# A change to a kernel

A Trainium2 kernel in raw Bass. Each change is traced through the code before it is run; then its result is given, and at the end why.

## The inputs

From the reference program:

~~~python
kernel_name = 'mk_vit_tower_d1_tok_img4096_r4_6351e1'
~~~

The reference program's inputs, by name, type and shape:

~~~text
x: float32 [32, 128, 64, 2]
L0_tok_log_dt: float32 [128]
L0_tok_B: float32 [128, 64, 2]
L0_tok_inv_A_real: float32 [128, 64]
L0_tok_A_imag: float32 [128, 64]
L0_attn_weight: float32 [1024, 1024]
L0_attn_bias: float32 [1024]
L0_ffn_W: float32 [1024, 1024]
L0_ffn_b: float32 [1024]
L0_ffn_A: float32 [4, 8, 1024]
L0_ffn_Bm: float32 [4, 1024, 8]
L0_ffn_Wr: float32 [4, 1024]
~~~

## The kernel

This version passes the check below. Parts that the changes do not touch are left out, as marked.

~~~python
from contextlib import ExitStack
from math import factorial, log, pi
import concourse.bass as bass
from concourse import mybir
F32 = mybir.dt.float32
F32R = mybir.dt.float32r
F16 = mybir.dt.float16
BF16 = mybir.dt.bfloat16
U32 = mybir.dt.uint32
ALU = mybir.AluOpType
ACT = mybir.ActivationFunctionType
AX = mybir.AxisListType
P = 128
C, H, N = 32, 128, 64
L = 1024
E, R = 4, 8
ER = E * R
G = ER + E
KB = L // P
HT = 8
TT = HT * C
TILES = H // HT
SUB = TT // P
HS = P // C
KL = 3 * ER + 2
HALF = L // 2
# ... lines 27 to 38 left out
EXPS = 14
NOT_SIGN = 0x7FFFFFFF
EXPONENT = 0x7F800000
# ... lines 42 to 47 stand in the diff
        return
    engine.wait_ge(semaphore, value)
def program(nc, x, log_dt, B, inv_A_real, A_imag, attn_w, attn_b, ffn_w, ffn_b, lora_a, lora_b,
            gate_w, out):
    with ExitStack() as ctx:
        def sb(name, shape, dt=F32):
            return ctx.enter_context(nc.sbuf_tensor(name, shape, dt))
        def sem(name):
            return ctx.enter_context(nc.semaphore(name))
        wa_hi = sb("wa_hi", [P, KB, L], F16)
        wa_lo = sb("wa_lo", [P, KB, L], F16)
        wf_hi = sb("wf_hi", [P, KB, L], F16)
        wf_lo = sb("wf_lo", [P, KB, L], F16)
        wg_hi = sb("wg_hi", [P, KB, G], F16)
        wg_lo = sb("wg_lo", [P, KB, G], F16)
        lb = sb("lb", [KL, L], F32R)
        ident = sb("ident", [P, P])
# ... lines 65 to 80 left out
        scale = sb("scale", [P, 2])
        unscale = sb("unscale", [P, 2])
# ... lines 83 to 85 left out
        decay = sb("decay", [P, HT, P])
# ... lines 87 to 93 left out
        h2_tok = sb("h2_tok", [P, SUB, L])
        xn = sb("xn", [P, L])
        x2 = sb("x2", [P, SUB, L])
        result = sb("result", [P, SUB, L])
# ... lines 98 to 104 left out
        lora_t = sb("lora_t", [KL, P], F32R)
# ... lines 106 to 108 left out
        turn, u = turn_u[:, 0, :, :], turn_u[:, 1, :, :]
# ... lines 110 to 114 left out
        def x2_part(i, part):
            return x2[:, i, :].bitcast(F16).rearrange("p (s k t) -> p s k t", s=2, k=KB)[:, part, :, :]
        ps_g1 = ctx.enter_context(nc.psum_tensor("ps_g1", [P, 2, HALF], F32))
        ps_g2 = ctx.enter_context(nc.psum_tensor("ps_g2", [P, 2, HALF], F32))
        ps_a = ctx.enter_context(nc.psum_tensor("ps_a", [P, 2, HALF], F32))
        ps_x = ctx.enter_context(nc.psum_tensor("ps_x", [P, HALF], F32))
        ps_p = ctx.enter_context(nc.psum_tensor("ps_p", [P, HALF], F32))
        def whole(ps):
            return ps[:, :, :].rearrange("p a b -> p (a b)")
# ... lines 124 to 128 left out
        s_fill = sem("fills_ready")
        s_pre_act = sem("prologue_act_done")
        s_pre_dve = sem("prologue_dve_done")
        s_pre_pe = sem("prologue_pe_done")
        s_q = sem("q_copied")
        s_wload = [sem(f"weight_block_loaded_{n}") for n in range(2 * KB)]
        s_wg = sem("lora_a_loaded")
# ... lines 136 to 145 stand in the diff
        s_wg_lo = sem("lora_a_lo_done")
        s_lb = sem("lora_b_loaded")
        s_lbn = sem("lora_b_split")
# ... lines 149 to 152 left out
        s_xt_sb = sem("x_transposed_copied")
        s_phase = sem("phase_ready")
        s_arg = sem("exponent_ready")
        s_quarter = sem("quarter_turn_added")
        s_round = sem("whole_turns_ready")
        s_frac = sem("turn_fractions_ready")
# ... lines 159 to 164 stand in the diff
        s_htok = sem("h_by_token_ready")
        s_nm1, s_nm2 = sem("minus_mean1_ready"), sem("minus_mean2_ready")
        s_ssq1, s_ssq2 = sem("square_sum1_ready"), sem("square_sum2_ready")
# ... lines 168 to 170 left out
        s_xn1, s_xn2 = sem("normalised1_ready"), sem("normalised2_ready")
        s_hi1, s_hi2 = sem("x1_hi_ready"), sem("x2_hi_ready")
        s_lo1, s_lo2 = sem("x1_lo_ready"), sem("x2_lo_ready")
        s_x1, s_x2 = sem("x1_transposed"), sem("x2_transposed")
        s_g1 = sem("attn_product_done")
        s_h2 = sem("h2_ready")
        s_proj = sem("projections_done")
        s_soft = sem("softmax_step_done")
        s_gexp = sem("gate_exponentials_ready")
        s_lora_t = sem("lora_transposed")
        s_lora_sb = sem("lora_transposed_copied")
# ... lines 182 to 187 stand in the diff
        ffn_rows = ffn_w.rearrange("(j p) i -> j p i", p=P)
        attn_slots = [h2_tok[:, 0, :], h2_tok[:, 1, :], xn[:, :], x2[:, 0, :], x2[:, 1, :], result[:, 0, :],
                      result[:, 1, :], spare[:, :]]
        wg_rows = spare[0:G, :]
# ... lines 192 to 203 stand in the diff
                "m_im": m_im[:, :, :].rearrange("p a b -> p (a b)")}
        used = dict.fromkeys(area, 0)
        def scratch(where, *shape):
# ... lines 207 to 229 left out
        ph, ph_k = scratch("x1_tok", NA, N), scratch("x1", NA, N)
        sc = turn_u[:, :, :, :].rearrange("p s a b -> p s (a b)")[:, :, 0:NA * N]\
            .rearrange("p s (a n) -> p s a n", n=N)
        cs, sn = sc[:, 0, :, :], sc[:, 1, :, :]
# ... lines 234 to 243 left out
        def columns(T, i):
            return bass.ds(T * HT + HS * i, HS)
        block = ctx.enter_context(nc.Block())
        @block.sync
        def _(sp):
            for dst, src in ((ldt, log_dt.rearrange("(h a) -> h a", a=1)), (ia, inv_A_real), (ai, A_imag),
                             (bb, B)):
                sp.dma_start(dst, src).then_inc(s_small, 16)
            def load_x(T):
                at_least(sp, s_xt, T)
# ... lines 254 to 269 stand in the diff
                sp.dma_start_transpose(x1_part(0), by_token(x1_tok[:, :], 0)).then_inc(s_x1, 16)
                sp.wait_ge(s_lo1, 2 * t + i + 1)
                sp.dma_start_transpose(x1_part(1), by_token(x1_tok[:, :], 1)).then_inc(s_x1, 16)
            def turn_x2(t, i):
                at_least(sp, s_g2, 2 * t + i - 1)
                sp.wait_ge(s_hi2, 2 * t + i + 1)
                sp.dma_start_transpose(x2_part(i, 0), by_token(x2_tok, 0)).then_inc(s_x2, 16)
                sp.wait_ge(s_lo2, 2 * t + i + 1)
# ... lines 278 to 288 stand in the diff
            for j in range(KB):
                sp.dma_start(lbm[:, j, :].rearrange("p (e r) -> p e r", e=E),
# ... lines 291 to 308 stand in the diff
                for i in range(SUB):
                    store(t - 1, i)
                    if i == 0 and t + 2 < TILES:
                        load_x(t + 2)
# ... lines 313 to 322 stand in the diff
                pe.wait_ge(s_x, 64 * T + 64)
                at_least(pe, s_xt_sb, T)
                for part in range(2):
                    for i in range(SUB):
                        rows = x_raw[:, i, :, :].rearrange("p d (n r) -> p r (d n)", r=2)[:, part, :]
                        mm = pe.transpose(ps_x[:, part * TT + i * P:part * TT + (i + 1) * P], rows,
# ... lines 329 to 335 stand in the diff
                    for q in range(HS):
# ... lines 337 to 354 stand in the diff
                x2_hi, x2_lo = x2_part(i, 0), x2_part(i, 1)
                for k in range(KB):
                    pe.matmul(ps_p[:, 0:G], x2_hi[:, k, :], wg_hi[:, k, :], start=k == 0, stop=False)
                    pe.matmul(ps_p[:, 0:G], x2_hi[:, k, :], wg_lo[:, k, :], start=False, stop=False)
                    mm = pe.matmul(ps_p[:, 0:G], x2_lo[:, k, :], wg_hi[:, k, :], start=False, stop=k == KB - 1)
                mm.then_inc(s_proj, 1)
            def ffn_part(t, i, ks):
                if 0 in ks:
                    at_least(pe, s_result, 2 * t + i)
                x2_hi, x2_lo = x2_part(i, 0), x2_part(i, 1)
                for k in ks:
                    for xs, ws in ((x2_hi, wf_hi), (x2_hi, wf_lo), (x2_lo, wf_hi)):
                        for o in range(2):
                            pe.matmul(ps_g2[:, o, :], xs[:, k, :], ws[:, k, o * HALF:(o + 1) * HALF],
                                      start=k == 0 and xs is x2_hi and ws is wf_hi, stop=False)
            def turn_lora(t, i):
                pe.wait_ge(s_soft, 6 * (2 * t + i) + 6)
                pe.transpose(ps_p[0:KL, P:2 * P], lora_split[:, :].bitcast(F32), ident[:, :])\
                    .then_inc(s_lora_t, 1)
            def ffn_end(t, i):
                pe.wait_ge(s_lora_sb, 2 * t + i + 1)
                for o in range(2):
                    mm = pe.matmul(ps_g2[:, o, :], lora_t[:, :], lb[:, o * HALF:(o + 1) * HALF],
                                   start=False, stop=True)
                mm.then_inc(s_g2, 1)
            def turn_lora_a():
                pe.wait_ge(s_wg, 32)
                for k in range(KB):
                    mm = pe.transpose(ps_p[:, k * G:(k + 1) * G], wg_rows[:, k * P:(k + 1) * P], ident[0:G, 0:G])
                mm.then_inc(s_wg_t, 1)
            def turn_lora_b():
                pe.wait_ge(s_lbn, 3)
                for o in range(2):
                    for j in range(4):
                        mm = pe.transpose(ps_g2[0:KL, o, j * P:(j + 1) * P], lbn[:, 4 * o + j, :].bitcast(F32),
# ... lines 390 to 424 stand in the diff
            def step(t, i):
                b = before(t, i)
                s4(*after(t, i))
                attn(t, i)
                project(*b)
                ffn_part(*b, range(0, 6))
                turn_lora(*b)
                ffn_part(*b, range(6, KB))
                ffn_end(*b)
            with pe.Fori(1, TILES - 1) as t:
                turn_x(t + 1)
                step(t, 0)
                step(t, 1)
            t = TILES - 1
            step(t, 0)
            attn(t, 1)
            project(t, 0)
            ffn_part(t, 0, range(0, 6))
            turn_lora(t, 0)
# ... lines 444 to 453 stand in the diff
                act.wait_ge(s_xt, T + 1)
                at_least(act, s_terms, 4 * T)
                act.activation(x_t[:, :, :].rearrange("p a b -> p (a b)"), ps_x[:, :], ACT.Copy)\
                    .then_inc(s_xt_sb, 1)
            def first_phases():
                act.wait_ge(s_pre_act, 6)
                for k in range(HT):
# ... lines 461 to 471 stand in the diff
                    .then_inc(s_quarter, 1)
            def decays(T):
                act.wait_ge(s_arg, T)
                act.activation(decay[:, :, :], decay[:, :, :], ACT.Exp).then_inc(s_decay, 1)
            def sines(T):
                act.wait_ge(s_frac, T + 1)
                act.activation(turn[:, :, :], turn[:, :, :], ACT.Sin, scale=-BELOW_TWO_PI).then_inc(s_sin, 1)
                act.preload_act_table_set("natural_log_exp_and_others")
            def square_1(T, i, rows=2 * KB + 1):
                act.wait_ge(s_nm1, 2 * T + i + 1)
                act.wait_ge(s_wsum, rows)
                act.activation(junk[:, :], whole(ps_a), ACT.Square, bias=stat_1[:, 1:2],
# ... lines 484 to 488 left out
            def rstd_guess(T, i, stat, ready, log, done):
                act.wait_ge(ready, 2 * T + i + 1)
                act.activation(stat[:, 3:4], stat[:, 2:3], ACT.Ln, bias=eps[:, :], scale=1 / L).then_inc(log, 1)
                act.wait_ge(log, 2 * T + i + 1)
                act.activation(stat[:, 4:5], stat[:, 3:4], ACT.Exp, scale=-0.5).then_inc(done, 1)
            def high_1(T, i):
                act.wait_ge(s_xn1, 2 * T + i + 1)
                at_least(act, s_x1, 32 * (2 * T + i))
                act.activation(by_token(x1_tok[:, :], 0), y[:, :], ACT.Copy).then_inc(s_hi1, 1)
            def high_2(t, i):
                act.wait_ge(s_xn2, 2 * t + i + 1)
                at_least(act, s_x2, 32 * (2 * t + i))
                act.activation(by_token(x2_tok, 0), xn[:, :], ACT.Copy).then_inc(s_hi2, 1)
            def gate_exp(t, i):
                act.wait_ge(s_soft, 6 * (2 * t + i) + 2)
                act.activation(gates[:, :], ps_p[:, ER:G], ACT.Exp, scale=unscale[:, 1:2], bias=stat_g[:, 1:2],
                               accum_out=stat_g[:, 2:3]).then_inc(s_gexp, 1)
            def row_sum(n, order):
                at_least(act, s_wsum, order)
                if n == 2 * KB:
                    act.wait_ge(s_wg, 32)
                    act.activation(junk[0:G, :], wg_rows, ACT.Abs, accum_out=f_sum[0:G, KB:KB + 1])\
                        .then_inc(s_wsum, 1)
                    return
# ... lines 513 to 590 stand in the diff
            square_2(0, 1)
            rstd_guess(0, 1, stat_2, s_ssq2, s_log2, s_y2)
            gate_exp(0, 0)
            high_2(0, 1)
            def step(t, i, waves):
# ... lines 596 to 598 left out
                if waves:
                    quarters(t + 1)
                    decays(t + 1)
                high_1(*n)
                if waves:
                    sines(t + 1)
# ... lines 605 to 608 left out
            with act.Fori(1, TILES - 1) as t:
                copy_x(t + 1)
                step(t, 0, True)
                step(t, 1, False)
            t = TILES - 1
            step(t, 0, False)
            square_2(t, 1)
            rstd_guess(t, 1, stat_2, s_ssq2, s_log2, s_y2)
# ... lines 617 to 622 stand in the diff
            pool.wait_ge(s_wall, 1)
            pool.affine_select(out=ident[:, :], in_=ident[:, :], compare_op=ALU.not_equal, fill=1.0, base=0,
# ... lines 625 to 629 left out
            def wave(dst, z, T):
                return pool.tensor_tensor(dst[:, :, :],
                                          z[:, bass.ds(T * HT, HT)].unsqueeze(2).broadcast_to((P, HT, P)),
                                          steps_b[:, :].unsqueeze(1).broadcast_to((P, HT, P)), ALU.mult)
            def waves(T):
                pool.wait_ge(s_frac, T)
                wave(phase, z_turn, T).then_inc(s_phase, 1)
                pool.wait_ge(s_u, T)
                wave(decay, z_re, T).then_inc(s_arg, 1)
# ... lines 639 to 650 left out
        def _(dve):
            done = [0]
            def link(op, *args, **kwargs):
                at_least(dve, s_pre_dve, done[0])
                done[0] += 1
                op(*args, **kwargs).then_inc(s_pre_dve, 1)
# ... lines 657 to 662 left out
            last.then_inc(s_fill, 1)
            dve.wait_ge(s_fill, 1)
# ... lines 665 to 712 left out
            dve.wait_ge(s_pre_act, 2)
            link(dve.scalar_tensor_tensor, out=em, in0=ex, scalar=1.0, in1=th, op0=ALU.add, op1=ALU.mult)
            dve.wait_ge(s_pre_act, 5)
# ... lines 716 to 725 left out
            for dst, part in ((wa, 0), (wb, 1)):
                tt(dst.rearrange("p s a n -> p (s a) n"), w2.rearrange("p s a n -> p (s a) n"),
                   g[:, part:part + 1, :].broadcast_to((P, 2 * KB, N)), ALU.mult)
            tt(qn[:, :, 0:N], wa[:, 0, :, :], wb[:, 1, :, :], ALU.subtract)
            link(dve.scalar_tensor_tensor, out=qn[:, :, N:2 * N], in0=wa[:, 1, :, :], scalar=-1.0,
                                          in1=wb[:, 0, :, :], op0=ALU.mult, op1=ALU.subtract)
            tt(qn[:, :, 2 * N:3 * N], wb[:, 1, :, :], wa[:, 0, :, :], ALU.subtract)
            assert done[0] == PRE
            def round_turns(T):
                dve.wait_ge(s_quarter, T + 1)
                dve.tensor_scalar(turn[:, :, :], phase[:, :, :], MAGIC, MAGIC, ALU.add, ALU.subtract)\
                    .then_inc(s_round, 1)
                dve.wait_ge(s_round, T + 1)
                dve.tensor_tensor(turn[:, :, :], turn[:, :, :], phase[:, :, :], ALU.subtract).then_inc(s_frac, 1)
            def make_u(T):
                dve.wait_ge(s_sin, T + 1)
# ... lines 742 to 747 stand in the diff
                at_least(dve, s_s4, J - 1)
                for part, dst in enumerate((m[:, i, :, :], m_im[:, :, :])):
                    c = x_t[:, part, i * P:(i + 1) * P].rearrange("p (h c) -> p h c", h=HS)\
                        .unsqueeze(2).broadcast_to((P, HS, KB, C))
                    f = (q1, q2)[part][:, :, columns(T, i)].rearrange("p a h -> p h a")\
                        .unsqueeze(3).broadcast_to((P, HS, KB, C))
                    if isinstance(T, int) and J == 0:
                        dve.wait_ge(s_q, part + 1)
                    dve.tensor_tensor(dst.rearrange("p h (a c) -> p h a c", a=KB), c, f, ALU.mult)\
                        .then_inc(s_terms, 1)
                dve.wait_ge(s_terms, 2 * J + 2)
                dve.tensor_tensor(m[:, i, :, :], m[:, i, :, :], m_im[:, :, :], ALU.add).then_inc(s_m, 1)
            def keep_h(T, i):
                J = 2 * T + i
                dve.wait_ge(s_s4, J + 1)
                dve.scalar_tensor_tensor(out=h_tok[:, i, :], in0=whole(ps_a), scalar=1.0, in1=bias_bc[:, :],
                                         op0=ALU.mult, op1=ALU.add, accum_out=stat_1[:, 0:1]).then_inc(s_htok, 1)
# ... lines 765 to 767 left out
            def newton(J, stat, guess, step_done):
                dve.wait_ge(guess, J + 1)
                dve.tensor_scalar(stat[:, 5:6], stat[:, 2:3], 1 / L, EPS, ALU.mult, ALU.add).then_inc(step_done, 1)
# ... lines 771 to 779 left out
            def normalise_1(T, i):
# ... lines 781 to 783 left out
                dve.tensor_scalar(y[:, :], whole(ps_a), stat_1[:, 1:2], stat_1[:, 7:8],
                                  ALU.add, ALU.mult).then_inc(s_xn1, 1)
# ... lines 786 to 790 left out
            def keep_h2(t, i):
                j = 2 * t + i
                dve.wait_ge(s_g1, j + 1)
                at_least(dve, s_result, j - 1)
                dve.scalar_tensor_tensor(out=h2_tok[:, i, :], in0=whole(ps_g1), scalar=unscale[:, 0:1],
                                         in1=h_tok[:, i, :], op0=ALU.mult, op1=ALU.add,
                                         accum_out=stat_2[:, 0:1]).then_inc(s_h2, 1)
                dve.wait_ge(s_h2, j + 1)
                dve.tensor_scalar(stat_2[:, 1:2], stat_2[:, 0:1], -1 / L, None, ALU.mult).then_inc(s_nm2, 1)
            def normalise_2(t, i):
                j = 2 * t + i
                newton(j, stat_2, s_y2, s_nw2)
                at_least(dve, s_lo2, j)
                dve.tensor_scalar(xn[:, :], h2_tok[:, i, :], stat_2[:, 1:2], stat_2[:, 7:8], ALU.add, ALU.mult)\
                    .then_inc(s_xn2, 1)
            def low_2(t, i):
                dve.wait_ge(s_hi2, 2 * t + i + 1)
                at_least(dve, s_x2, 32 * (2 * t + i))
                dve.tensor_tensor(by_token(x2_tok, 1), xn[:, :], by_token(x2_tok, 0), ALU.subtract)\
                    .then_inc(s_lo2, 1)
            def gate_begin(t, i):
                k = 6 * (2 * t + i)
                dve.wait_ge(s_proj, 2 * t + i + 1)
                dve.tensor_reduce(stat_g[:, 0:1], ps_p[:, ER:G], AX.X, ALU.max).then_inc(s_soft, 1)
# ... lines 815 to 817 left out
            def gate_end(t, i):
# ... lines 819 to 828 left out
                at_least(dve, s_lora_t, 2 * t + i)
# ... lines 830 to 832 left out
                dve.tensor_tensor(lora_split[:, 2 * ER:3 * ER], lora[:, :],
                                  lora_split[:, 0:ER].bitcast(F32), ALU.subtract).then_inc(s_soft, 1)
            def copy_lora(t, i):
                dve.wait_ge(s_lora_t, 2 * t + i + 1)
                at_least(dve, s_g2, 2 * t + i)
# ... lines 838 to 844 stand in the diff
                dve.wait_ge(s_wsum, count)
                dve.tensor_reduce(top[:, k, 0:1], sums[:, :], AX.X, ALU.max).then_inc(s_top, 1)
            def split_scales(k):
                pw, sc, un = power[:, k:k + 1], scale[:, k:k + 1], unscale[:, k:k + 1]
                dve.wait_ge(s_wall, k + 2)
                dve.tensor_scalar(pw, top[:, k, 1:2], 1e-30, None, ALU.max).then_inc(s_power, 1)
                dve.wait_ge(s_power, 5 * k + 1)
                dve.tensor_scalar(pw.bitcast(U32), pw.bitcast(U32), EXPONENT, None, ALU.bitwise_and)\
                    .then_inc(s_power, 1)
                dve.wait_ge(s_power, 5 * k + 2)
                dve.reciprocal(sc, pw).then_inc(s_power, 1)
                dve.wait_ge(s_power, 5 * k + 3)
# ... lines 857 to 868 stand in the diff
                dve.tensor_scalar(lbb, lbb, bias_stat[:, 1:2], None, ALU.subtract).then_inc(s_lbn, 1)
                dve.wait_ge(s_lbn, 1)
                dve.tensor_copy(lbn[:, :, 0:ER], lbm)
                dve.tensor_copy(lbn[:, :, 2 * ER:3 * ER], lbm)
                dve.tensor_copy(lbn[:, :, KL - 2:KL - 1], lbb.unsqueeze(2)).then_inc(s_lbn, 1)
                dve.wait_ge(s_lbn, 2)
                dve.tensor_tensor(lbn[:, :, ER:2 * ER], lbm, lbn[:, :, 0:ER].bitcast(F32), ALU.subtract)
                dve.tensor_tensor(lbn[:, :, KL - 1:KL], lbb.unsqueeze(2), lbn[:, :, KL - 2:KL - 1].bitcast(F32),
# ... lines 877 to 883 stand in the diff
            split_scales(0)
# ... lines 885 to 920 stand in the diff
            low_1(1, 0)
            keep_h2(0, 1)
            gate_begin(0, 0)
            normalise_2(0, 1)
            gate_end(0, 0)
            copy_lora(0, 0)
            low_2(0, 1)
            def step(t, i, following, waves):
                n, b = after(t, i), before(t, i)
                finish(t - 1, i)
                keep_h(*n)
                if following:
                    make_m(t + 1, i)
# ... lines 934 to 945 left out
            with dve.Fori(1, TILES - 1) as t:
                step(t, 0, True, True)
                step(t, 1, True, False)
            t = TILES - 1
            step(t, 0, False, False)
            finish(t - 1, 1)
            keep_h2(t, 1)
            gate_begin(t, 0)
            normalise_2(t, 1)
            gate_end(t, 0)
            low_2(t, 1)
            copy_lora(t, 0)
            finish(t, 0)
# ... lines 959 to 965 stand in the diff
    import numpy as np
    import concourse.bacc as bacc
# ... lines 968 to 974 left out
    args.append(nc.dram_tensor("out", (C, H, L), F32, kind="ExternalOutput").ap())
    program(nc, *args)
    result = run_bass_kernel_spmd(nc, [arrays], core_ids=[0])
    return result.results[0]["out"]
~~~

## The check

Each version is built for the chip and then run in the instruction-level simulator with its race detector on. The run must end, and the outputs must be finite and agree with the reference within bounds. A version can fail by a data race, a semaphore race, a deadlock, NaN or inf, wrong values, a read of memory that it has not written, or a refusal by the build. The simulator fills memory that was never written with NaN and refuses most reads of bytes that still belong to an earlier tile.

## Change 1, to the kernel above

~~~diff
--- before.py
+++ after.py
@@ -42,6 +42,7 @@
 BELOW_PI = 3.1415925
 BELOW_TWO_PI = 6.283185
 NA = KB + 2
+TURN_ORDER = (0, 1, 2, 3, 6, 5, 4, 7)
 PRE = EXPS + 40
 def at_least(engine, semaphore, value):
     if isinstance(value, int) and value <= 0:
@@ -136,10 +137,10 @@
         s_wsum = sem("weight_row_sums_done")
         s_top = sem("weight_top_over_blocks")
         s_wall = sem("weight_top_over_partitions")
+        s_wt = sem("attn_weight_block_transposed")
         s_power = sem("weight_power_done")
         s_whi = sem("weight_hi_done")
         s_wlo = sem("weight_lo_done")
-        s_wa = [sem("attn_weight_transposed_0"), sem("attn_weight_transposed_1")]
         s_wf = sem("ffn_weight_transposed")
         s_wg_t = sem("lora_a_transposed")
         s_wg_hi = sem("lora_a_hi_done")
@@ -159,6 +160,7 @@
         s_decay = sem("decay_ready")
         s_sin = sem("sines_ready")
         s_u = sem("u_ready")
+        s_decay_0, s_u_0 = sem("first_half_decay_ready"), sem("first_half_u_ready")
         s_terms = sem("m_terms_ready")
         s_m = sem("m_ready")
         s_s4 = sem("s4_product_done")
@@ -182,6 +184,7 @@
         s_g2 = sem("ffn_product_done")
         s_result = sem("result_ready")
         s_out = [sem("result_stored_0"), sem("result_stored_1")]
+        s_g2_last, s_result_last = sem("last_ffn_half_done"), sem("last_result_half_ready")
         x_rows = x.rearrange("c h n r -> h c (n r)")
         out_rows = out.rearrange("c h l -> h c l")
         attn_rows = attn_w.rearrange("(j p) i -> j p i", p=P)
@@ -192,12 +195,15 @@
         def raw_block(n):
             return attn_slots[n] if n < KB else stage[:, n - KB, :]
         def split_block(n, part):
-            if n < KB:
-                return (wf_hi, wf_lo)[part][:, n, :]
             return by_token(result[:, n - KB, :] if n < KB + 2 else stage[:, n - KB - 2, :], part)
-        def weight_block(n, part):
-            w = ((wa_hi, wa_lo), (wf_hi, wf_lo))[n // KB][part]
-            return w[:, :, n % KB * P:(n % KB + 1) * P]
+        def turned_block(n, part):
+            return (wf_hi, wf_lo)[part][:, :, (n - KB) * P:(n - KB + 1) * P]
+        def attn_columns(n, part, ks):
+            return (wa_hi, wa_lo)[part][:, ks, n * P:(n + 1) * P]
+        def attn_pieces(n):
+            if n == 6:
+                return [(ps_x[:, :], slice(0, 4)), (ps_p[:, :], slice(4, KB))]
+            return [(whole((ps_g2, ps_g1, ps_g2, ps_g1, ps_g2, ps_a, None, ps_g2)[n]), slice(0, KB))]
         area = {"y": y[:, :], "x1_tok": x1_tok[:, :], "params": params[:, :], "x1": x1[:, :],
                 "m": m[:, :, :, :].rearrange("p a b c -> p (a b c)"),
                 "h_tok": h_tok[:, :, :].rearrange("p a b -> p (a b)"),
@@ -254,16 +260,11 @@
                 for i in range(SUB):
                     for twice in range(2):
                         sp.dma_start(x_raw[:, i, twice, :], x_rows[columns(T, i), :, :]).then_inc(s_x, 16)
-            def load_weights(first, end):
-                for n in range(first, end):
-                    src = attn_rows[n] if n < KB else ffn_rows[n - KB]
-                    sp.dma_start(raw_block(n), src).then_inc(s_wload[n], 16)
             def turn_weights(first, end):
                 for n in range(first, end):
-                    landed = s_wa[n // 4] if n < KB else s_wf
                     for part, ready in enumerate((s_whi, s_wlo)):
                         sp.wait_ge(ready, n + 1)
-                        sp.dma_start_transpose(weight_block(n, part), split_block(n, part)).then_inc(landed, 16)
+                        sp.dma_start_transpose(turned_block(n, part), split_block(n, part)).then_inc(s_wf, 16)
             def turn_x1(t, i):
                 at_least(sp, s_g1, 2 * t + i)
                 sp.wait_ge(s_hi1, 2 * t + i + 1)
@@ -278,11 +279,14 @@
                 sp.dma_start_transpose(x2_part(i, 1), by_token(x2_tok, 1)).then_inc(s_x2, 16)
             def store(t, i):
                 sp.wait_ge(s_result, 2 * t + i + 1)
-                sp.dma_start(out_rows[columns(t, i), :, :], result[:, i, :]).then_inc(s_out[i], 16)
+                for q in range(HS):
+                    sp.dma_start(out_rows[HT * t + HS * i + q, :, :], result[q * C:(q + 1) * C, i, :])\
+                        .then_inc(s_out[i], 16)
             load_x(0)
-            load_weights(0, KB)
             sp.dma_start(bias_bc[:, :], attn_b.unsqueeze(0).broadcast_to((P, L))).then_inc(s_bias, 16)
-            load_weights(KB, 2 * KB)
+            sp.wait_ge(s_wload[4], 16)
+            for n in range(KB, 2 * KB):
+                sp.dma_start(raw_block(n), ffn_rows[n - KB]).then_inc(s_wload[n], 16)
             load_x(1)
             sp.wait_ge(s_pre_dve, PRE)
             sp.wait_ge(s_pre_pe, 2)
@@ -291,18 +295,15 @@
                              lora_b[:, j * P:(j + 1) * P, :].rearrange("e p r -> p e r")).then_inc(s_lb, 16)
             sp.dma_start(lbb, ffn_b.rearrange("(j p) -> p j", p=P),
                          allow_slow_non_contiguous=True).then_inc(s_lb, 16)
-            turn_weights(0, 3)
             turn_x1(0, 0)
-            turn_weights(3, KB)
+            sp.wait_ge(s_wt, KB)
+            sp.wait_ge(s_wsum, KB)
             sp.dma_start(wg_rows[0:ER, :], lora_a.rearrange("e r i -> (e r) i")).then_inc(s_wg, 16)
             sp.dma_start(wg_rows[ER:G, :], gate_w).then_inc(s_wg, 16)
+            turn_x1(0, 1)
             load_x(2)
-            turn_x1(0, 1)
-            sp.wait_ge(s_wa[0], 128)
-            sp.wait_ge(s_wa[1], 128)
-            turn_weights(KB, KB + 5)
+            turn_weights(KB, 2 * KB)
             turn_x2(0, 0)
-            turn_weights(KB + 5, 2 * KB)
             turn_x1(1, 0)
             turn_x2(0, 1)
             for t in range(1, TILES):
@@ -313,10 +314,15 @@
                     if (t, i) != (TILES - 1, 1):
                         turn_x1(*after(t, i))
                     turn_x2(t, i)
-            for i in range(SUB):
-                store(TILES - 1, i)
-            for i in range(SUB):
-                sp.wait_ge(s_out[i], 16 * TILES)
+            t = TILES - 1
+            store(t, 0)
+            for o in range(2):
+                sp.wait_ge(s_result_last, o + 1)
+                for q in range(HS if o == 0 else 2):
+                    sp.dma_start(out_rows[HT * t + HS + q, :, o * HALF:(o + 1) * HALF],
+                                 result[q * C:(q + 1) * C, 1, o * HALF:(o + 1) * HALF]).then_inc(s_out[1], 16)
+            sp.wait_ge(s_out[0], 64 * TILES)
+            sp.wait_ge(s_out[1], 64 * (TILES - 1) + 128)
         @block.tensor
         def _(pe):
             def turn_x(T):
@@ -329,7 +335,10 @@
                                           ident[:, :])
                 mm.then_inc(s_xt, 1)
             def s4(T, i):
-                pe.wait_ge(s_u, T + 1)
+                if isinstance(T, int) and (T, i) == (0, 0):
+                    pe.wait_ge(s_u_0, 1)
+                else:
+                    pe.wait_ge(s_u, T + 1)
                 pe.wait_ge(s_m, 2 * T + i + 1)
                 at_least(pe, s_xn1, 2 * T + i)
                 for a in range(KB):
@@ -337,18 +346,25 @@
                         mm = pe.matmul(ps_a[q * C:(q + 1) * C, a // 4, (a % 4) * P:(a % 4 + 1) * P],
                                        m[:, i, q, a * C:(a + 1) * C], u[:, HS * i + q, :], start=True, stop=True)
                 mm.then_inc(s_s4, 1)
-            def attn(t, i, halves=(0, 1)):
-                if 0 in halves:
-                    pe.wait_ge(s_x1, 32 * (2 * t + i + 1))
-                    at_least(pe, s_h2, 2 * t + i)
-                for k in range(KB):
+            def attn_part(t, i, ks, halves=(0, 1)):
+                for k in ks:
                     for part, ws in ((0, wa_hi), (0, wa_lo), (1, wa_hi)):
                         for o in halves:
                             mm = pe.matmul(ps_g1[:, o, :], x1_part(part)[:, k, :], ws[:, k, o * HALF:(o + 1) * HALF],
                                            start=k == 0 and part == 0 and ws is wa_hi,
                                            stop=k == KB - 1 and part == 1)
-                if 1 in halves:
-                    mm.then_inc(s_g1, 1)
+                return mm
+            def attn(t, i):
+                pe.wait_ge(s_x1, 32 * (2 * t + i + 1))
+                at_least(pe, s_h2, 2 * t + i)
+                attn_part(t, i, range(KB)).then_inc(s_g1, 1)
+            def turn_weight(n):
+                pe.wait_ge(s_wload[n], 16)
+                for ps, ks in attn_pieces(n):
+                    for k in range(ks.start, ks.stop):
+                        mm = pe.transpose(ps[:, (k - ks.start) * P:(k - ks.start + 1) * P],
+                                          raw_block(n)[:, k * P:(k + 1) * P], ident[:, :])
+                mm.then_inc(s_wt, 1)
             def project(t, i):
                 pe.wait_ge(s_x2, 32 * (2 * t + i + 1))
                 at_least(pe, s_lora_sb, 2 * t + i)
@@ -390,35 +406,54 @@
                                           ident[:, :])
                     mm.then_inc(s_lbt, 1)
             pe.wait_ge(s_const, 3)
-            turn_x(0)
             pe.wait_ge(s_pre_dve, EXPS + 1)
             pe.transpose(ps_p[:, 0:P], zr.rearrange("p a b -> p (a b)"), ident[:, :]).then_inc(s_pre_pe, 1)
             pe.wait_ge(s_pre_dve, EXPS + 8)
             pe.transpose(ps_a[:, 0, 0:P], zt.rearrange("p a b -> p (a b)"), ident[:, :]).then_inc(s_pre_pe, 1)
+            turn_x(0)
             for first, dst, ready in ((0, ps_g1, PRE - 1), (N, ps_g2, PRE)):
                 pe.wait_ge(s_pre_dve, ready)
                 for a in range(KB):
                     mm = pe.transpose(dst[:, a // 4, (a % 4) * P:(a % 4 + 1) * P], qn[:, a, first:first + 2 * N],
                                       ident[:, :])
                 mm.then_inc(s_pre_pe, 1)
+            pe.wait_ge(s_q, 2)
+            turn_weight(0)
+            turn_weight(1)
             s4(0, 0)
+            pe.wait_ge(s_wlo, 1)
+            turn_weight(2)
+            pe.wait_ge(s_wlo, 2)
+            turn_weight(3)
+            pe.wait_ge(s_xt_sb, 1)
+            pe.wait_ge(s_pre_act, 3)
+            turn_weight(6)
+            pe.wait_ge(s_xn1, 1)
+            turn_weight(5)
+            pe.wait_ge(s_wlo, 3)
+            turn_weight(4)
+            pe.wait_ge(s_x1, 32)
+            pe.wait_ge(s_wlo, 4)
+            attn_part(0, 0, range(0, 4), (0,))
+            pe.wait_ge(s_wlo, 5)
+            turn_weight(7)
+            attn_part(0, 0, range(4, KB), (0,))
+            pe.wait_ge(s_wlo, 6)
+            s4(0, 1)
+            pe.wait_ge(s_wlo, KB)
+            attn_part(0, 0, range(KB), (1,)).then_inc(s_g1, 1)
             turn_x(1)
-            s4(0, 1)
-            pe.wait_ge(s_q, 2)
-            pe.wait_ge(s_wa[0], 128)
-            attn(0, 0, (0,))
-            pe.wait_ge(s_wa[1], 128)
-            attn(0, 0, (1,))
             turn_lora_a()
+            attn(0, 1)
             turn_lora_b()
-            s4(1, 0)
-            attn(0, 1)
             pe.wait_ge(s_wg_hi, 1)
             pe.wait_ge(s_wg_lo, 1)
             project(0, 0)
             pe.wait_ge(s_lb_sb, 2)
             pe.wait_ge(s_wf, 32 * KB)
-            ffn_part(0, 0, range(0, 6))
+            ffn_part(0, 0, range(0, 4))
+            s4(1, 0)
+            ffn_part(0, 0, range(4, 6))
             turn_lora(0, 0)
             ffn_part(0, 0, range(6, KB))
             ffn_end(0, 0)
@@ -444,10 +479,17 @@
             ffn_part(t, 0, range(6, KB))
             ffn_end(t, 0)
             project(t, 1)
-            ffn_part(t, 1, range(0, 6))
-            turn_lora(t, 1)
-            ffn_part(t, 1, range(6, KB))
-            ffn_end(t, 1)
+            pe.wait_ge(s_h2, 2 * TILES)
+            for o in range(2):
+                cols = slice(o * HALF, (o + 1) * HALF)
+                for k in range(KB):
+                    if (o, k) == (0, 6):
+                        turn_lora(t, 1)
+                    for part, ws in ((0, wf_hi), (0, wf_lo), (1, wf_hi)):
+                        pe.matmul(ps_g1[:, o, :], x2_part(1, part)[:, k, :], ws[:, k, cols],
+                                  start=k == 0 and part == 0 and ws is wf_hi, stop=False)
+                pe.wait_ge(s_lora_sb, 2 * TILES)
+                pe.matmul(ps_g1[:, o, :], lora_t[:, :], lb[:, cols], start=False, stop=True).then_inc(s_g2_last, 1)
         @block.scalar
         def _(act):
             def copy_x(T):
@@ -461,11 +503,10 @@
                     a = act.activation(phase[:, k, :], steps_b[:, :], ACT.Identity, scale=z_turn[:, k:k + 1],
                                        bias=quarter[:, :])
                 a.then_inc(s_quarter, 1)
-            def first_decays():
-                act.wait_ge(s_pre_act, 3)
-                for k in range(HT):
+            def first_decays(half):
+                for k in range(HS * half, HS * half + HS):
                     a = act.activation(decay[:, k, :], steps_b[:, :], ACT.Exp, scale=z_re[:, k:k + 1])
-                a.then_inc(s_decay, 1)
+                a.then_inc((s_decay_0, s_decay)[half], 1)
             def quarters(T):
                 act.wait_ge(s_phase, T)
                 act.activation(phase[:, :, :], phase[:, :, :], ACT.Identity, bias=quarter[:, :])\
@@ -513,78 +554,95 @@
                 act.wait_ge(s_wload[n], 16)
                 acc = w_sum[:, n:n + 1] if n < KB else f_sum[:, n - KB:n - KB + 1]
                 act.activation(junk[:, :], raw_block(n), ACT.Abs, accum_out=acc).then_inc(s_wsum, 1)
-            def weight_hi(first, end):
+            def attn_hi(n):
+                act.wait_ge(s_power, 5)
+                act.wait_ge(s_wt, TURN_ORDER.index(n) + 1)
+                for ps, ks in attn_pieces(n):
+                    a = act.activation(attn_columns(n, 0, ks), ps.rearrange("p (k o) -> p k o", o=P), ACT.Copy,
+                                       scale=scale[:, 0:1])
+                a.then_inc(s_whi, 1)
+            def ffn_hi(first, end):
                 for n in range(first, end):
-                    act.wait_ge(s_power, 5 * (n // KB) + 5)
-                    if n >= KB:
-                        act.wait_ge(s_wlo, max(n - 1, KB))
-                    act.activation(split_block(n, 0), raw_block(n), ACT.Copy, scale=scale[:, n // KB:n // KB + 1])\
-                        .then_inc(s_whi, 1)
+                    act.wait_ge(s_power, 10)
+                    act.wait_ge(s_wlo, max(n - 1, KB))
+                    act.activation(split_block(n, 0), raw_block(n), ACT.Copy, scale=scale[:, 1:2]).then_inc(s_whi, 1)
+            for n in range(KB):
+                act.dma_start(raw_block(n), attn_rows[n]).then_inc(s_wload[n], 16)
             act.preload_act_table_set("exp_and_others")
+            act.wait_ge(s_fill, 1)
+            row_sum(0, 0)
             act.wait_ge(s_small, 64)
-            act.wait_ge(s_fill, 1)
             act.wait_ge(s_pre_dve, EXPS + 1)
             act.activation(th, zr[:, 0, :], ACT.Tanh, scale=0.5).then_inc(s_pre_act, 1)
             act.activation(ex, zr[:, 0, :], ACT.Exp).then_inc(s_pre_act, 1)
             act.wait_ge(s_pre_pe, 1)
             act.activation(z_re[:, :], ps_p[:, 0:P], ACT.Copy).then_inc(s_pre_act, 1)
-            copy_x(0)
             act.wait_ge(s_const, 3)
+            act.wait_ge(s_pre_act, 3)
+            first_decays(0)
             act.wait_ge(s_pre_dve, EXPS + 9)
             act.activation(wexp, wexp, ACT.Exp).then_inc(s_pre_act, 1)
-            first_decays()
             act.preload_act_table_set("trig_and_small")
+            act.wait_ge(s_pre_dve, EXPS + 12)
+            act.activation(sn, ph, ACT.Sin, scale=-BELOW_TWO_PI)
             act.wait_ge(s_pre_dve, EXPS + 13)
-            act.activation(sn, ph, ACT.Sin, scale=-BELOW_TWO_PI)
             act.activation(cs, ph_k, ACT.Sin, bias=half_pi[:, :], scale=-BELOW_TWO_PI).then_inc(s_pre_act, 1)
             act.wait_ge(s_pre_pe, 2)
             act.activation(z_turn[:, :], ps_a[:, 0, 0:P], ACT.Copy).then_inc(s_pre_act, 1)
             first_phases()
-            for n in range(4):
-                row_sum(n, n)
+            copy_x(0)
             act.wait_ge(s_bias, 16)
             act.activation(bias_bc[:, :], bias_bc[:, :], ACT.Copy, accum_out=bias_stat[:, 0:1])\
                 .then_inc(s_bias_act, 1)
-            row_sum(4, 4)
+            for n in range(1, 4):
+                row_sum(n, n)
             act.wait_ge(s_pre_pe, 3)
             act.activation(q1[:, :, :].rearrange("p a b -> p (a b)"), whole(ps_g1), ACT.Copy).then_inc(s_q, 1)
             act.wait_ge(s_pre_pe, 4)
             act.activation(q2[:, :, :].rearrange("p a b -> p (a b)"), whole(ps_g2), ACT.Copy).then_inc(s_q, 1)
             sines(0)
-            for n in range(5, KB):
+            for n in range(4, KB):
                 row_sum(n, n)
             act.wait_ge(s_bias_dve, 1)
             act.activation(bias_bc[:, :], bias_bc[:, :], ACT.Identity, bias=bias_stat[:, 1:2],
                            accum_out=bias_stat[:, 2:3]).then_inc(s_bias_act, 1)
-            weight_hi(0, 4)
+            attn_hi(0)
             square_1(0, 0, KB)
             rstd_guess(0, 0, stat_1, s_ssq1, s_log1, s_y1)
-            weight_hi(4, 5)
+            attn_hi(1)
             high_1(0, 0)
-            weight_hi(5, KB)
-            copy_x(1)
+            attn_hi(2)
+            attn_hi(3)
+            attn_hi(4)
+            attn_hi(5)
+            first_decays(1)
+            attn_hi(6)
+            attn_hi(7)
             for n in range(KB, KB + 5):
                 row_sum(n, n)
-            quarters(1)
-            decays(1)
             square_1(0, 1, KB + 5)
             rstd_guess(0, 1, stat_1, s_ssq1, s_log1, s_y1)
-            for n in range(KB + 5, 2 * KB + 1):
+            for n in range(KB + 5, KB + 7):
                 row_sum(n, n)
             high_1(0, 1)
-            sines(1)
-            weight_hi(KB, KB + 5)
+            for n in range(KB + 7, 2 * KB + 1):
+                row_sum(n, n)
             square_2(0, 0)
             rstd_guess(0, 0, stat_2, s_ssq2, s_log2, s_y2)
-            weight_hi(KB + 5, 2 * KB)
+            ffn_hi(KB, KB + 4)
+            copy_x(1)
+            ffn_hi(KB + 4, 2 * KB)
             act.wait_ge(s_wlo, 2 * KB)
             high_2(0, 0)
             act.wait_ge(s_wg_t, 1)
             act.activation(wg_hi[:, :, :].rearrange("p k o -> p (k o)"), ps_p[:, 0:KB * G], ACT.Copy,
                            scale=scale[:, 1:2]).then_inc(s_wg_hi, 1)
+            quarters(1)
+            decays(1)
             for o in range(2):
                 act.wait_ge(s_lbt, o + 1)
                 act.activation(lb[:, o * HALF:(o + 1) * HALF], ps_g2[0:KL, o, :], ACT.Copy).then_inc(s_lb_sb, 1)
+            sines(1)
             square_1(1, 0)
             rstd_guess(1, 0, stat_1, s_ssq1, s_log1, s_y1)
             high_1(1, 0)
@@ -617,6 +675,10 @@
             gate_exp(t, 0)
             high_2(t, 1)
             gate_exp(t, 1)
+            act.wait_ge(s_result_last, 2)
+            for q in range(2, HS):
+                act.dma_start(out_rows[HT * t + HS + q, :, HALF:L], result[q * C:(q + 1) * C, 1, HALF:L])\
+                    .then_inc(s_out[1], 16)
         @block.gpsimd
         def _(pool):
             pool.memset(ident[:, :], 0.0).then_inc(s_wall, 1)
@@ -742,6 +804,12 @@
                 dve.wait_ge(s_decay, T + 1)
                 at_least(dve, s_s4, 2 * T)
                 dve.tensor_tensor(u[:, :, :], decay[:, :, :], turn[:, :, :], ALU.mult).then_inc(s_u, 1)
+            def make_first_u(half):
+                heads = slice(HS * half, HS * half + HS)
+                dve.wait_ge(s_sin, 1)
+                dve.wait_ge((s_decay_0, s_decay)[half], 1)
+                dve.tensor_tensor(u[:, heads, :], decay[:, heads, :], turn[:, heads, :], ALU.mult)\
+                    .then_inc((s_u_0, s_u)[half], 1)
             def make_m(T, i):
                 J = 2 * T + i
                 dve.wait_ge(s_xt_sb, T + 1)
@@ -838,7 +906,7 @@
                 dve.tensor_copy(lora_t[:, :], ps_p[0:KL, P:2 * P]).then_inc(s_lora_sb, 1)
             def finish(t, i):
                 dve.wait_ge(s_g2, 2 * t + i + 1)
-                at_least(dve, s_out[i], 16 * t)
+                at_least(dve, s_out[i], 64 * t)
                 dve.scalar_tensor_tensor(out=result[:, i, :], in0=whole(ps_g2), scalar=unscale[:, 1:2],
                                          in1=h2_tok[:, i, :], op0=ALU.mult, op1=ALU.add).then_inc(s_result, 1)
             def weight_top(k, sums, count):
@@ -857,12 +925,26 @@
                 dve.tensor_scalar(sc, sc, WSCALE, None, ALU.mult).then_inc(s_power, 1)
                 dve.tensor_scalar(un, pw, 1 / (WSCALE * XSCALE), None, ALU.mult).then_inc(s_power, 1)
                 dve.wait_ge(s_power, 5 * k + 5)
-            def weight_lo(first, end):
+            def attn_lo(n):
+                dve.wait_ge(s_whi, n + 1)
+                for ps, ks in attn_pieces(n):
+                    a = dve.scalar_tensor_tensor(out=attn_columns(n, 1, ks),
+                                                 in0=ps.rearrange("p (k o) -> p k o", o=P), scalar=scale[:, 0:1],
+                                                 in1=attn_columns(n, 0, ks), op0=ALU.mult, op1=ALU.subtract)
+                a.then_inc(s_wlo, 1)
+            def ffn_lo(first, end):
                 for n in range(first, end):
                     dve.wait_ge(s_whi, n + 1)
-                    dve.scalar_tensor_tensor(out=split_block(n, 1), in0=raw_block(n),
-                                             scalar=scale[:, n // KB:n // KB + 1], in1=split_block(n, 0),
-                                             op0=ALU.mult, op1=ALU.subtract).then_inc(s_wlo, 1)
+                    dve.scalar_tensor_tensor(out=split_block(n, 1), in0=raw_block(n), scalar=scale[:, 1:2],
+                                             in1=split_block(n, 0), op0=ALU.mult, op1=ALU.subtract)\
+                        .then_inc(s_wlo, 1)
+            def finish_last(o):
+                cols = slice(o * HALF, (o + 1) * HALF)
+                dve.wait_ge(s_g2_last, o + 1)
+                at_least(dve, s_out[1], 64 * (TILES - 1))
+                dve.scalar_tensor_tensor(out=result[:, 1, cols], in0=ps_g1[:, o, :], scalar=unscale[:, 1:2],
+                                         in1=h2_tok[:, 1, cols], op0=ALU.mult, op1=ALU.add)\
+                    .then_inc(s_result_last, 1)
             def split_lora_b():
                 dve.wait_ge(s_lb, 16 * (KB + 1))
                 dve.tensor_scalar(lbm, lbm, LORA_SCALE, None, ALU.mult)
@@ -877,7 +959,7 @@
                                   ALU.subtract).then_inc(s_lbn, 1)
             round_turns(0)
             make_m(0, 0)
-            make_u(0)
+            make_first_u(0)
             dve.wait_ge(s_bias_act, 1)
             dve.tensor_scalar(bias_stat[:, 1:2], bias_stat[:, 0:1], -1 / L, None, ALU.mult).then_inc(s_bias_dve, 1)
             weight_top(0, w_sum, KB)
@@ -885,36 +967,36 @@
             dve.wait_ge(s_bias_act, 2)
             dve.tensor_scalar(bias_stat[:, 3:4], bias_stat[:, 2:3], 1 / L, None, ALU.mult).then_inc(s_bias_dve, 1)
             dve.wait_ge(s_bias_dve, 2)
-            weight_lo(0, 2)
             keep_h(0, 0)
-            weight_lo(2, 3)
+            attn_lo(0)
             normalise_1(0, 0)
-            weight_lo(3, 4)
+            attn_lo(1)
             low_1(0, 0)
+            for n in range(2, 6):
+                attn_lo(n)
+            make_first_u(1)
             make_m(0, 1)
-            weight_lo(4, 6)
+            for n in range(6, KB):
+                attn_lo(n)
             keep_h(0, 1)
-            weight_lo(6, KB)
             round_turns(1)
             normalise_1(0, 1)
-            make_m(1, 0)
             low_1(0, 1)
-            make_u(1)
-            split_lora_b()
+            keep_h2(0, 0)
             weight_top(1, f_sum, 2 * KB + 1)
             split_scales(1)
             dve.tensor_scalar(lora_split[:, KL - 2:KL], ones[:, 0:2], scale[:, 1:2], XSCALE, ALU.mult, ALU.mult)\
                 .then_inc(s_lbn, 1)
-            weight_lo(KB, KB + 4)
-            keep_h2(0, 0)
-            weight_lo(KB + 4, KB + 5)
             normalise_2(0, 0)
-            weight_lo(KB + 5, 2 * KB)
+            ffn_lo(KB, 2 * KB)
             low_2(0, 0)
+            split_lora_b()
             dve.wait_ge(s_wg_hi, 1)
             dve.scalar_tensor_tensor(out=wg_lo[:, :, :].rearrange("p k o -> p (k o)"), in0=ps_p[:, 0:KB * G],
                                      scalar=scale[:, 1:2], in1=wg_hi[:, :, :].rearrange("p k o -> p (k o)"),
                                      op0=ALU.mult, op1=ALU.subtract).then_inc(s_wg_lo, 1)
+            make_m(1, 0)
+            make_u(1)
             keep_h(1, 0)
             make_m(1, 1)
             normalise_1(1, 0)
@@ -959,7 +1041,8 @@
             gate_begin(t, 1)
             gate_end(t, 1)
             copy_lora(t, 1)
-            finish(t, 1)
+            finish_last(0)
+            finish_last(1)
 _INS = ["x", "L0_tok_log_dt", "L0_tok_B", "L0_tok_inv_A_real", "L0_tok_A_imag", "L0_attn_weight",
         "L0_attn_bias", "L0_ffn_W", "L0_ffn_b", "L0_ffn_A", "L0_ffn_Bm", "L0_ffn_Wr"]
 def kernel(**inputs):
~~~

### Trace

1. The diff, hunk by hunk.
 - Constants: adds `TURN_ORDER`.
 - Semaphores: adds `s_wt`, `s_decay_0`, `s_u_0`, `s_g2_last`, `s_result_last`; removes `s_wa`.
 - Block helpers: `turned_block` (wf only), `attn_columns` (wa), `attn_pieces` (ps_g2, ps_g1, ps_a, ps_x+ps_p).
 - SP: the attention loads leave this queue, ffn transposes go to `s_wf`, each store becomes four DMAs of 16, and the tail is split by halves.
 - PE: attention weights are transposed on PE (`turn_weight`), attn(0,0) is split into parts, s4(1,0) moves later, and the last ffn goes to ps_g1.
 - ACT: first_decays in halves, `attn_hi`/`ffn_hi`, attention loads, and `copy_x(1)`, `quarters(1)`, `decays(1)`, `sines(1)` moved later; two closing stores.
 - DVE: `make_first_u`, `attn_lo`, `ffn_lo`, `finish_last`, 64 per tile on `s_out`; make_m(1,0), make_u(1), split_lora_b moved later.

2. Can the turned blocks overwrite PSUM still being read? PE order is 0,1,2,3,6,5,4,7, equal to `TURN_ORDER`, so `s_wt` thresholds for hi(0..7) are 1,2,3,4,7,6,5,8. Blocks 0 and 1 follow `pe.wait_ge(s_q, 2)`, which frees ps_g1 and ps_g2. Block 2 (ps_g2) waits `s_wlo` 1 and block 3 (ps_g1) waits 2. Block 6 waits `s_xt_sb` 1 and `s_pre_act` 3, the readers of ps_x and ps_p. Block 5 (ps_a) waits `s_xn1` 1, behind keep_h, square_1 and normalise_1. Block 4 waits 3 and block 7 waits 5. DVE runs lo in numeric order, so each threshold names the right block.

3. Does the split attn(0,0) read columns before they exist? Half 0 uses wa columns 0–511, blocks 0–3, after `pe.wait_ge(s_wlo, 4)`; that also frees both banks of ps_g1 from block 3. Half 1 uses blocks 4–7 after `s_wlo` KB. The layout agrees: a transpose of `raw_block(n)[:, k*P:(k+1)*P]` gives [in, out], and `attn_columns` is wa[:, k, nP:(n+1)P].

4. Do hi, lo and the turns wait in a circle? hi(4) needs `s_wt` 7, which needs PE past `s_xn1` 1 and `s_wlo` 3; lo(2) needs hi(2), which needs `s_wt` 3. hi(7) needs `s_wt` 8, after `s_wlo` 5 and `s_x1` 32. `s_x1` 32 needs high_1(0,0) and low_1(0,0), both issued before hi(2) and lo(2). make_first_u(1) needs `s_decay` 1 from first_decays(1), which ACT issues after hi(5); at that point DVE has only lo(5) in front. This stretch advances.

5. u and decay halves: s4(0,0) uses heads 0–3 after `s_u_0` 1, and s4(0,1) waits `s_u` 1, set by make_first_u(1). `s_pre_act` counts keep their order: th 1, ex 2, z_re 3, wexp 4, cs 5, z_turn 6. The moved read of `ph` at `EXPS + 12` depends on left-out lines, so nothing is concluded from it.

6. Moved tile-1 work is next. On DVE, after `keep_h(0, 1)` the text reads `round_turns(1)`, then `normalise_1(0, 1)`, then `low_1(0, 1)`. `round_turns(T)` starts with `dve.wait_ge(s_quarter, T + 1)`, so T = 1 needs the value 2. Who raises `s_quarter`? first_phases raises it once (`a.then_inc(s_quarter, 1)`), giving 1; `quarters(1)` raises it to 2. The printed code has no other raise before the loop.

7. Where is `quarters(1)` on ACT now? The diff deletes it from its old place before `square_1(0, 1, KB + 5)` and inserts it after the `s_wg_hi` activation. Between the two places ACT must pass, in its own order: square_1(0,1), rstd_guess(0,1), row sums, `high_1(0, 1)`, further row sums, square_2(0,0), ffn_hi, copy_x(1), high_2(0,0) and the wg_hi copy.

8. Can ACT pass `high_1(0, 1)` without DVE? It begins `act.wait_ge(s_xn1, 2 * T + i + 1)`, which for (0,1) is 2. `s_xn1` is raised by normalise_1: (0,0) gives 1 and (0,1) gives 2. DVE issues normalise_1(0,1) only after round_turns(1). So DVE holds at `s_quarter` 2 while the value is 1, and ACT holds at `s_xn1` 2 while the value is 1.

9. Could a different engine break the cycle? Pool's wave(1) supplies `s_phase` after `s_frac` 1, and can do so, but the consumer is `quarters(1)`, still queued behind high_1 on ACT. PE raises neither semaphore; after attn half 1 it needs `s_x1` 64 for attn(0,1), which also depends on high_1(0,1). SP holds at turn_x1(0,1) on `s_hi1` 2. The waits are on in-order streams: the Trainium skill's PSUM page describes the ScalarE and VectorE queues as strict FIFO, so neither engine can take the later instruction first. In the old order `quarters(1)` preceded square_1(0,1), so `s_quarter` reached 2 without needing normalise_1(0,1). The cycle is new.

10. Would another moved wait have failed anyway? keep_h2(0,0) needs `s_g1` 1, from attn half 1 after `s_wlo` 8, all reachable. ffn_hi waits `max(n - 1, KB)`: n = 8 and 9 wait 8, which frees the attention blocks in result; n = 10 waits 9, which frees raw 8 in stage. No second cycle is needed.

11. Stores: four DMAs of 16 give 64 per tile, matching `64 * t`. The last half-stores are 4 + 2 from SP and 2 from ACT, 8 × 16 = 128, equal to the final wait. Each output row h takes `result[q*C:(q+1)*C]`, the same (h c) order as before. The last ffn writes ps_g1 after `s_h2` 2·TILES, so keep_h2(15,1) has finished reading it, and `s_lora_sb` 32 comes from copy_lora(15,1), which needs `s_lora_t` 32, raised by `turn_lora(t, 1)` within the last ffn, and `s_g2` only to 31. These close.

12. Weighing: the PSUM reuse and counts traced hold, and no race was found ahead of the cycle. The cycle of steps 6–9 is fixed by program order and met on every schedule, in the prologue before any output is stored. Forecast: DVE stays at round_turns(1) waiting for `s_quarter` 2, ACT stays at high_1(0,1) waiting for `s_xn1` 2, and the run should end as a deadlock.

Verdict before the run: it deadlocks (chance of passing: 3 in 100).

### Result

The version deadlocked.

~~~text
DeadlockException: Deadlock detected!
simulate(): machine quiescent with 16 timeline(s) still parked — deadlock:
  Core 0: ACT waits for DVE, DVE waits for ACT.
  The program has branches, so an instruction said to be still to come may never run.
  Core 0: ACT is stuck at I-2000 (EventSemaphore, just before kernel.py:538): normalised1_ready (Sem169) is 1 and must be >= 2. DVE I-2465
~~~

## Trying a fix

Steps 6 to 9 found it: ACT's wait for `normalised1_ready` 2 (value 1) is `high_1(0, 1)`, held behind DVE's `round_turns(1)`; the DVE line is cut. Move that call beside `make_u(1)`. Also `lora_split` now raises `s_lbn` before `split_lora_b`, falsifying its counts; restore their order.

~~~diff
--- before.py
+++ after.py
@@ -980,5 +980,4 @@
                 attn_lo(n)
             keep_h(0, 1)
-            round_turns(1)
             normalise_1(0, 1)
             low_1(0, 1)
@@ -986,14 +985,15 @@
             weight_top(1, f_sum, 2 * KB + 1)
             split_scales(1)
-            dve.tensor_scalar(lora_split[:, KL - 2:KL], ones[:, 0:2], scale[:, 1:2], XSCALE, ALU.mult, ALU.mult)\
-                .then_inc(s_lbn, 1)
             normalise_2(0, 0)
             ffn_lo(KB, 2 * KB)
             low_2(0, 0)
             split_lora_b()
+            dve.tensor_scalar(lora_split[:, KL - 2:KL], ones[:, 0:2], scale[:, 1:2], XSCALE, ALU.mult, ALU.mult)\
+                .then_inc(s_lbn, 1)
             dve.wait_ge(s_wg_hi, 1)
             dve.scalar_tensor_tensor(out=wg_lo[:, :, :].rearrange("p k o -> p (k o)"), in0=ps_p[:, 0:KB * G],
                                      scalar=scale[:, 1:2], in1=wg_hi[:, :, :].rearrange("p k o -> p (k o)"),
                                      op0=ALU.mult, op1=ALU.subtract).then_inc(s_wg_lo, 1)
+            round_turns(1)
             make_m(1, 0)
             make_u(1)
~~~

`normalise_1(0, 1)` no longer needs `quarters(1)`, so ACT reaches it; `round_turns(1)` then supplies `s_frac` 2 for `sines(1)`. With `split_lora_b` first, `s_lbn` 1, 2 and 3 again mean its own steps, and PE's wait for 3 covers `lbn`. The risk is a hidden race: scratch areas and some Pool lines are left out, and no run has tested the later prologue or the split tail. A pass is more likely than not. Chance of passing: 77 in 100.

The patched version failed with a data race.

~~~text
RaceCondition: Single-core race (core 0)
WRITE(junk) without proper synchronization with prior op WRITE(junk) which is Activation instruction #71, but this WRITE is only synchronized with Activation instructions through #70.
Prior Instruction I-2007 : ACT Activation wait:S[lora_a_loaded]>=32 out=[dt.bfloat16@junk_set:[[1024, 36], [1, 1024]], dt.float32@f_sum_set+8:[[9, 36], [1, 1]]] in=[dt.float32@spare_set:[[1024, 36], [1, 1024]], 0, 1, 0] func=ActivationFunctionType.Abs  update:S[weight_row_sums_done]++1
Current Instruction I-2009 : ACT Activation wait:S[minus_mean2_ready]>=1 out=[dt.bfloat16@junk_set:[[1024, 128], [1, 1024]], dt.float32@stat_2_set+2:[[8, 128], [1, 1]]] in=[dt.float32@h2_tok_set:[[2048, 128], [1, 1024]], dt.float32@stat_2_set+1:[[8, 128], [1, 1]], 1, 0] func=ActivationFunctionType.Square  update:S[square_sum2_ready]++1
~~~

### A second try, on top of the first

The deadlock is gone; its repair let the run reach a second fault that it had hidden. ACT's I-2007 is `row_sum(2 * KB, ...)`: it writes `junk` and raises `s_wsum` to 17. I-2009, the Square of `square_2(0, 0)`, writes `junk` again but waits only for `s_nm2` 1, which DVE reaches from `keep_h2(0, 0)`. ACT has waited on `s_wsum` only up to 16, so it is synchronised through #70, not #71. Before the change, `weight_hi(KB, KB + 5)` stood between them, and its wait for `s_power` 10 covered sum 17 through `weight_top(1, ...)`. The change put `square_2(0, 0)` directly behind the sums. The repair can supply a wait for `s_wsum` 17 there; `square_1` has its own `rows` wait, and the other `junk` writers are separated by their sum or square waits.

~~~diff
--- before.py
+++ after.py
@@ -628,4 +628,5 @@
             for n in range(KB + 7, 2 * KB + 1):
                 row_sum(n, n)
+            act.wait_ge(s_wsum, 2 * KB + 1)
             square_2(0, 0)
             rstd_guess(0, 0, stat_2, s_ssq2, s_log2, s_y2)
~~~

The seventeenth increment comes from ACT's own preceding instruction, whose input waits are already met, so the new wait must end and orders both writes of `junk`. No later increment of `s_wsum` exists, so no count changes. The remaining risk is another race in the reordered prologue or in the split tail, neither of which has been run this far; the counts there, 960 and 1088 on `s_out[1]`, close on paper. Chance of passing: 79 in 100.

The patched version passed the check.

The pass confirms that the prologue and the split tail now run to the end; the patched version was not run on a chip. The patch cures the deadlock and keeps the change's moves. It gives up only the early place of `round_turns(1)` and of the `lora_split` constant. No run tested the `s_lbn` reordering alone, so that hunk is not proven. No printed line reads `junk`, so its added wait orders two writes of a discarded value. On the printed lines that wait changes no result; it only answers the race detector.

## Why change 1 failed

Two in-order streams that each hold the other's release behind a wait deadlock on every schedule. The rule comes from the code's waits plus the Trainium skill's PSUM page: ScalarE and VectorE queues are strict FIFO. Before the change, `quarters(1)` preceded `square_1(0, 1, KB + 5)`, which protected the same DVE lines. A chip would hang too (not run).

The second fault has its own rule: the race detector reports two overlapping ScalarE writes of one buffer as a race unless a wait or an explicit drain covers the first, and a wait on another engine's semaphore serves only if its chain includes that write.

The trace in hindsight. The forecast was right, and by the real cause. Steps 6 to 8 decided it, and their counts hold when recounted. The first message settles the ACT half; DVE's semaphore is not named in it, but the code leaves `round_turns(1)` as the place where DVE stands.

The `TURN_ORDER` thresholds 1,2,3,4,7,6,5,8, the 128 of the closing stores and `s_g2` 31 recount correctly.

Left untraced was the moved `split_lora_b`: the `lora_split` increment came ahead of its `s_lbn` waits. It lay behind the deadlock, and no run showed it, because the first try already restored the order. Also untraced was `square_2(0, 0)`, which followed the row sums with no wait on `s_wsum` between. The second run showed that one as a race on `junk`; it stands behind `high_1(0, 1)` and plays no part in the deadlock. Step 5 left the moved read of `ph` open, as its lines are left out; the patched version passed with that read in place.

To carry over. When a producer is moved later on one in-order engine, find every wait on its semaphore on the other engines, and check that nothing queued behind that wait is needed by what now stands ahead of the producer. When two increments of one semaphore swap order, recount each wait between them. When work that stood between two writes of one buffer moves away, check whether its wait was what ordered them.
